# A change to a kernel

A Trainium2 kernel in raw Bass. Each change is traced through the code before it is run; then its result is given, and at the end why.

## The inputs

From the reference program:

~~~python
kernel_name = 'mk_conv_preact_d2_conv_nchw256_r4_b4fd0d'
~~~

The reference program's inputs, by name, type and shape:

~~~text
x: float32 [8, 64, 24, 24]
L0_conv_w_off: float32 [128, 64, 3, 3]
L0_conv_gamma: float32 [64]
L0_conv_beta: float32 [64]
L0_conv_w_pw: float32 [64, 64]
L1_conv_w1: float32 [8, 64]
L1_conv_b1: float32 [8]
L1_conv_w2: float32 [64, 8]
L1_conv_b2: float32 [64]
~~~

## The kernel

This version passes the check below. Parts that the changes do not touch are left out, as marked.

~~~python
import concourse.bass as bass
from concourse import mybir
from contextlib import ExitStack
def deform_conv_then_covariance_attention(nc, x, w_off, gamma, beta, w_pw, w1, b1, w2, b2, out):
    f32 = mybir.dt.float32
    i32 = mybir.dt.int32
    u32 = mybir.dt.uint32
    ALU = mybir.AluOpType
    ACT = mybir.ActivationFunctionType
    AXX = mybir.AxisListType.X
    MAX = bass.bass_isa.ReduceOp.max
    P = 128
    B, C, H, W = x.shape
    HID = w1.shape[0]
    T = B // 2
    PIX = H * W
    HH = H // 2
    Q = HH * W
    GR = W + 4
    GN = GR * GR
    GW = GR * (GR + 1)
    MR, MC = HH + 2, W + 2
    NP = HH // 2
    BANK = 512
    TP = Q // 3
    UNITS = 3 * T
    MAGIC = 1.5 * 2.0 ** 23
    ITERS = 5
    OUT_DVE = (0, 2)
    OUT_ACT = (1, 3)
    EPS = 1e-5
    TWO_BITS = 0x40000000
    STATS = 6
    x_pair = x.rearrange("(t par) c h w -> (par c) t (h w)", par=2)
    out_pair = out.rearrange("(t par) c h w -> (par c) t (h w)", par=2)
    w_off_rows = w_off.rearrange("(c par) i kh kw -> par c (i kh kw)", par=2)
    ctx = ExitStack()
    with ctx:
        def sb(name, shape, dt=f32):
            return ctx.enter_context(nc.sbuf_tensor(name, shape, dt))
        def sem(name):
            return ctx.enter_context(nc.semaphore(name))
# ... lines 43 to 68 left out
        iotaq = sb("position", [P, B, Q])
        iotag = sb("map_coordinate", [P, W])
        f_row0 = sb("offset_row_base", [P, 1])
        chan = sb("channel", [P, 1])
        rowcol0 = sb("first_row_col", [P, 2])
# ... lines 74 to 82 left out
        far = sb("largest_abs_offset", [P, B, Q])
# ... lines 84 to 86 left out
        vd = sb("row_difference", [P, Q])
        xd = sb("sampled", [P, B, Q])
        top8 = sb("top8", [P, 8])
        at8 = sb("at8", [P, 8], u32)
        zero = sb("zero", [P, 1])
        count = sb("far_count", [P, 1])
        most = sb("far_images_and_places_max", [1, 1])
        rounds_max = sb("rounds_max", [P, 1])
        mosti = sb("rounds_max_int", [P, 1], i32)
        signs = sb("image_excess_signs", [P, B])
        excess = sb("image_excess", [P, B])
        weight64 = sb("image_times_channels", [P, B])
        counts = sb("far_images_and_places", [P, 3])
        spare = sb("spare", [P, Q])
        found = sb("found", [P, 8])
        slp = sb("first_slot_place", [P, 4])
        slrc = sb("first_slot_row_col", [P, 2])
        stent = sb("first_slot_tents", [P, 2, W])
        sw = sb("first_slot_weights", [P, H, W])
        mask = sb("slot_mask", [P, B, Q])
        sl = sb("slot_scalars", [P, 8])
        slr = sb("slot_row_col", [P, 2])
        gidx = sb("gather_rows", [P, 2], u32)
# ... lines 110 to 137 left out
        S = sb("ns_s", [P, T, C])
        X = sb("ns_u_and_factor", [P, T, 1 + C])
# ... lines 140 to 145 left out
        yo = sb("result", [P, B, Q])
        gmap_d = nc.dram_tensor("gmap_scratch", [B * C, GN], f32).ap()
        off_d = nc.dram_tensor("offset_scratch", [P * B * Q, 2], f32).ap()
        off_dv = off_d.rearrange("(p b q) k -> p b (q k)", p=P, b=B)
        ps = ctx.enter_context(nc.psum_tensor("ps", [P, 8, BANK], f32))
        pstat = ps[:, 4, :]
        NS_HALF = ((0, T // 2), (T // 2, T))
        Q_BANK, S_BANK = (2, 3), (6, 7)
        XT_BANK = (0, 1, 2, 3, 5, 6)
        XT_ACT = (1, 3, 5)
        NAT_BANK = (5, 0, 1)
# ... lines 157 to 159 left out
        places = pstat[:, 224:224 + Q]
# ... lines 161 to 165 left out
        dve_steps = sem("dve_steps")
# ... lines 167 to 193 left out
        off_saved = sem("offsets_in_dram")
# ... lines 195 to 206 left out
        places_ps = sem("far_places_in_psum")
        counts_ok = sem("far_images_and_places_counted")
        counts_ps = sem("far_counts_in_psum")
        most_ok = sem("most_far_counts_ready")
        zeroed = sem("far_samples_zeroed")
        sums_ok = sem("bn_sums_ready")
        count_ok = sem("far_count_ready")
        rounds_max_ok = sem("far_count_max_ready")
        rounds_ok = sem("rounds_ready")
        rows_ok = sem("gather_rows_ready")
        slot_map_in = sem("slot_map_in")
        slot_off_in = sem("slot_offset_in")
        slot_rc_ok = sem("first_slot_row_col_ready")
        tents_ok = sem("first_slot_tents_ready")
        bn_mv = sem("bn_moments_ready")
        bn_ps = sem("bn_channel_in_psum")
        bn_v = sem("bn_var_ready")
        bn_sd = sem("bn_std_ready")
        bn_ok = sem("bn_scale_ready")
# ... lines 226 to 263 left out
        class Steps:
            def __init__(self, eng, s, base=0, carrier=None):
                self.eng, self.s, self.base, self.n, self.carrier = eng, s, base, 0, carrier
            def then(self, ins):
                self.n = self.n + 1
                ins.then_inc(self.s, 1)
            def wait(self):
                self.eng.wait_ge(self.s, self.base + self.n)
                if self.carrier is not None:
                    self.eng.sem_inc(self.carrier, 1)
            def link(self, ins):
                self.then(ins)
                self.wait()
        def interior(b, p0, r0, c0):
            return gmap[p0:p0 + C, b, 0:GN].rearrange("p (r k) -> p r k", k=GR)[:, r0:r0 + H, c0:c0 + W]
        def conv_window(image_map, first, pairs):
            win = image_map[:, first:first + 2 * GR * pairs].rearrange("p (m k) -> p m k", k=2 * GR)
            return win[:, :, 0:2 * (GR - 2)].rearrange("p m (a k) -> p m a k", a=2)[:, :, :, 0:W]
        def windows(ap, n, step):
            return bass.AP(ap.tensor, ap.offset, [list(ap.ap[0]), [step, n]] + [list(d) for d in ap.ap[1:]])
        def a_level(g):
            t0, t1 = NS_HALF[g]
            return ps[:, Q_BANK[g], 0:(t1 - t0) * (1 + C)].rearrange("p (t c) -> p t c", c=1 + C)
        def b_level(g):
            t0, t1 = NS_HALF[g]
            return ps[:, S_BANK[g], 0:(t1 - t0) * (1 + C)].rearrange("p (t c) -> p t c", c=1 + C)
        def rows(ap):
            return ap.rearrange("p (r k) -> p r k", k=W)
        def rows3(ap):
            return ap.rearrange("p d (r k) -> p d r k", k=W)
        chans, place, in_seven, at_seven, at_first, code = (found[:, j:j + 1] for j in range(6))
        def x_unit(u, first, cols):
            at = 2 * P * (u % 2) + first
            return ps[0:TP, XT_BANK[u // 2], at:at + cols]
        def xt_group(g):
            return xt[:, 2 * g:2 * g + 2].rearrange("p u h c -> p (u h c)"), ps[0:TP, XT_BANK[g], 0:4 * P]
        yot, x1t = (ap[:].rearrange("p (t a) q -> p t (a q)", a=2) for ap in (yo, x1))
        block = ctx.enter_context(nc.Block())
        @block.sync
        def _(sp):
# ... lines 304 to 307 left out
            def copy_half_map(b):
                for hh in range(2):
                    first = GR * (1 + HH * hh) + 1
                    sp.dma_start(hmap[C * hh:C * hh + C, b].rearrange("p r k -> p (r k)"),
                                 gmap[0:C, b, first:first + MR * GR]).then_inc(half_map_in[b], 16)
            def save_map(b):
                sp.dma_start(gmap_d[bass.ds(b * C, C), :], gmap[0:C, b, 0:GN]).then_inc(gmap_saved, 16)
            def save_offsets(b):
                sp.wait_ge(off_ok, b + 1)
                sp.dma_start(off_dv[:, b, :], off[:, b].rearrange("p q k -> p (q k)")).then_inc(off_saved, 16)
            sp.wait_ge(gm_ok, 1)
            copy_half_map(0)
# ... lines 320 to 333 left out
            sp.wait_ge(gmap_saved, 16 * B)
            sp.wait_ge(off_saved, 16 * B)
            sp.wait_ge(out_done, 16 * T)
        @block.gpsimd
        def _(pool):
            steps = Steps(pool, pool_steps)
            nc.gpsimd.memset(gmap[:, :, 0:2 * GR + 2], 0.0).then_inc(maps_zero, 1)
            nc.gpsimd.memset(gmap[:, :, (H + 1) * GR + 2:GW], 0.0).then_inc(maps_zero, 1)
            nc.gpsimd.memset(windows(gmap[:, :, 3 * GR - 2:3 * GR + 2], H - 1, GR), 0.0).then_inc(maps_zero, 1)
            whole = dict(allow_small_or_imprecise_dtypes=True)
            steps.link(nc.gpsimd.iota(iotaq[:], [[1, B * Q]], base=0, channel_multiplier=0, **whole))
            steps.link(nc.gpsimd.iota(iotag[:], [[1, W]], base=1, channel_multiplier=0, **whole))
            steps.link(nc.gpsimd.iota(f_row0[:], [[0, 1]], base=0, channel_multiplier=B * Q, **whole))
            steps.link(nc.gpsimd.iota(rowcol0[:, 1:2], [[0, 1]], base=1, channel_multiplier=0, **whole))
            for hh in range(2):
                half = slice(C * hh, C * hh + C)
                steps.link(nc.gpsimd.iota(chan[half], [[0, 1]], base=0, channel_multiplier=1, **whole))
                steps.link(nc.gpsimd.iota(rowcol0[half, 0:1], [[0, 1]], base=1 + HH * hh, channel_multiplier=0,
                                          **whole))
# ... lines 353 to 356 left out
            pool.sem_inc(positions_ok, 1)
            pool.wait_ge(wpn_zero, 1)
            for hh in range(2):
                half = slice(C * hh, C * hh + C)
                pool.dma_start(wpn[half, half], w_pw).then_inc(small_in, 16)
                pool.dma_start(w1n[:, hh, :], w1).then_inc(small_in, 16)
                pool.dma_start(w2n[half, :], w2).then_inc(small_in, 16)
                pool.dma_start(gb[half, 0:1], gamma.rearrange("(c k) -> c k", k=1)).then_inc(small_in, 16)
                pool.dma_start(gb[half, 1:2], beta.rearrange("(c k) -> c k", k=1)).then_inc(small_in, 16)
                pool.dma_start(b2s[half, :], b2.rearrange("(c k) -> c k", k=1)).then_inc(small_in, 16)
            pool.dma_start(b1s[:], b1.rearrange("(c k) -> c k", k=1)).then_inc(small_in, 16)
            def gather_map():
                nc.gpsimd.indirect_dma_start(slm[:].rearrange("p r k -> p (r k)"), None, gmap_d,
                                             bass.IndirectOffsetOnAxis(gidx[:, 1:2], 0)).then_inc(slot_map_in, 16)
            def gather_offset():
                nc.gpsimd.indirect_dma_start(slo[:], None, off_d, bass.IndirectOffsetOnAxis(gidx[:, 0:1], 0)
                                             ).then_inc(slot_off_in, 16)
            pool.wait_ge(gmap_saved, 16 * B)
            pool.wait_ge(rows_ok, 1)
            gather_map()
            pool.wait_ge(off_saved, 16 * B)
            pool.wait_ge(rows_ok, 2)
            gather_offset()
            g = nc.gpsimd
            ch, at, q, row = (slp[:, j:j + 1] for j in range(4))
            steps.then(g.tensor_scalar(ch, in_seven, chans, -float(Q) / C, ALU.max, ALU.mult))
            steps.link(g.tensor_scalar(at, at_seven, at_first, None, ALU.max))
            steps.link(g.tensor_scalar(q, ch, at, None, ALU.add))
            steps.link(g.tensor_scalar(row, q, 1.0 / W, 0.5 / W - 0.5, ALU.mult, ALU.add))
            steps.link(g.tensor_scalar(slrc[:, 0:1], row, MAGIC, MAGIC, ALU.add, ALU.subtract))
            steps.link(g.tensor_scalar(slrc[:, 1:2], slrc[:, 0:1], -float(W), q, ALU.mult, ALU.add))
            steps.link(g.tensor_tensor(slrc[:], slrc[:], rowcol0[:], ALU.add))
            pool.wait_ge(slot_off_in, 16)
            steps.link(g.tensor_tensor(slrc[:], slrc[:], slo[:], ALU.add))
            g.tensor_scalar(slrc[:], slrc[:], 0.0, float(H + 1), ALU.max, ALU.min).then_inc(slot_rc_ok, 1)
            pool.wait_ge(most_ok, 1)
            more = nc.gpsimd.value_load(most[0:1, :].bitcast(i32))
            with nc.gpsimd.If(more > TWO_BITS):
                pool.wait_ge(count_ok, 1)
                nc.gpsimd.partition_all_reduce(rounds_max[:], count[:], P, MAX).then_inc(rounds_max_ok, 1)
                pool.wait_ge(rounds_ok, 1)
                rounds = nc.gpsimd.value_load(mosti[0:1, :])
                with nc.gpsimd.Fori(0, rounds) as n:
                    pool.wait_ge(rows_ok, n + 3)
                    pool.sem_inc(pool_held, 1)
                    gather_map()
                    gather_offset()
        @block.scalar
        def _(act):
            for par in range(2):
                act.dma_start(wn[C * par:C * par + C, :], w_off_rows[par]).then_inc(w_in, 16)
            def gn1_std(g, t0, t1):
                act.wait_ge(gn1_v, g)
                nc.scalar.activation(v1[:, t0:t1], v1[:, t0:t1], ACT.Sqrt, bias=eps[:]).then_inc(gn1_sd, 1)
            def normalised(b):
                t, src = b // 2, slice(C * (b % 2), C * (b % 2) + C)
                full = xp_[src, t, :].rearrange("p (r k) -> p r k", k=W)
                return full, dict(func=ACT.Identity, bias=nb1[src, t:t + 1], scale=r1[src, t:t + 1])
            def fill_gmap(b):
                if b == 0:
                    act.wait_ge(maps_zero, 3)
                full, gn = normalised(b)
                nc.scalar.activation(interior(b, 0, 2, 2), full, **gn).then_inc(gm_ok, 1)
            def left_differences(b, par):
                act.wait_ge(dx_ok, b + 1)
                if b >= 2:
                    act.wait_ge(image_done, b)
                nc.scalar.copy(rows3(hrow[:, par]), windows(dx[:, par, 0:HH, 0:W], 3, MC - 1)).then_inc(left_ok, 1)
                if b >= 2:
                    act.wait_ge(along, 4 * (b - 2) + 4)
                nc.scalar.copy(rows(mrow[:, par]), hmap[:, b, 0:HH, 1:1 + W]).then_inc(above_ok, 1)
            def positive_parts(b, par):
                act.wait_ge(conv_ok, b + 1)
                if b >= 2:
                    act.wait_ge(chosen, 2 * (b - 2) + 2)
                kq = ps[:, 2 * par:2 * par + 2, 0:Q].rearrange("p a (m k) -> p k a m", k=2)
                nc.scalar.activation(pos[:, par].rearrange("p k (a m) -> p k a m", a=2), kq,
                                     ACT.Relu).then_inc(pos_ok, 1)
            def save_offsets(b, par):
                flat = off[:, b].rearrange("p q k -> p (q k)")
                nc.scalar.copy(flat.rearrange("p (k n) -> p k n", k=2),
                               ps[:, 2 * par:2 * par + 2, 0:Q]).then_inc(off_ok, 1)
            def abs_parts(b, par):
                act.wait_ge(off_ok, b + 1)
                if b >= 2:
                    act.wait_ge(across, 2 * (b - 2) + 2)
                nc.scalar.activation(ab[:, par], off[:, b].rearrange("p q k -> p k q"), ACT.Abs).then_inc(abs_ok, 1)
            def far_mask(b):
                act.wait_ge(far_ok, b + 1)
                nc.scalar.activation(mask[:, b], far[:, b], ACT.Relu, bias=neg1[:],
                                     accum_out=excess[:, b:b + 1]).then_inc(mask_ok, 1)
            gn1_std(1, 0, 1)
            act.wait_ge(gn1_ok, 1)
            fill_gmap(0)
            fill_gmap(1)
            act.wait_ge(wtrans, 2)
            nc.scalar.copy(wt[:, 3:6, :].rearrange("p a n -> p (a n)"), ps[:, 6, 0:3 * P]).then_inc(singles_ok, 1)
            for b in range(B):
                if b == 0:
# ... lines 456 to 476 left out
            nc.scalar.copy(w1t[:], ps[:, 7, P:P + HID])
            nc.scalar.copy(w2t[:], ps[0:HID, 7, 2 * P:3 * P]).then_inc(wready, 1)
            nc.scalar.activation(xmean[:], mv1[:, :, 0], ACT.Identity, scale=-1.0).then_inc(act_steps, 1)
            act.wait_ge(act_steps, 1)
            def center_x(t):
                nc.scalar.activation(xp_[:, t], xp_[:, t], ACT.Identity, bias=xmean[:, t:t + 1]).then_inc(xc_ok, 1)
            for t in range(2):
                center_x(t)
            act.wait_ge(places_ps, 1)
            act.wait_ge(rows_ok, 1)
            nc.scalar.activation(xr[:, 0], places, ACT.Sign, accum_out=counts[:, 1:2])
            nc.scalar.activation(xr[:, 1], mask[:, B - 1], ACT.Sign, accum_out=counts[:, 2:3]).then_inc(counts_ok, 1)
            def sum_of_squares(g, b0, b1):
                act.wait_ge(zeroed, g + 1)
                nc.scalar.activation(x1[:, b0:b1], xd[:, b0:b1], ACT.Square,
                                     accum_out=sums[:, g, 1:2]).then_inc(sums_ok, 1)
            sum_of_squares(0, 0, STATS)
            for t in range(2, T):
                center_x(t)
            act.wait_ge(positions_ok, 1)
            act.wait_ge(slot_rc_ok, 1)
            for k in range(2):
                last = nc.scalar.activation(stent[:, k], iotag[:], ACT.Abs, bias=slrc[:, k:k + 1], scale=-1.0)
            last.then_inc(act_steps, 1)
            act.wait_ge(act_steps, 2)
            nc.scalar.activation(stent[:], stent[:], ACT.Relu, bias=1.0, scale=-1.0).then_inc(tents_ok, 1)
            sum_of_squares(1, STATS, B)
            act.wait_ge(bn_v, 1)
            nc.scalar.activation(bnv[:, 0:1], bnv[:, 0:1], ACT.Sqrt, bias=eps[:], scale=-1.0).then_inc(bn_sd, 1)
            act.wait_ge(bn_ok, 1)
            for b in range(0, B, 2):
                act.wait_ge(slot_put, b // 2 + 2)
                nc.scalar.activation(xr[:, b:b + 2, :], xd[:, b:b + 2, :], ACT.Relu, bias=bnv[:, 3:4],
                                     scale=bnv[:, 1:2]).then_inc(xr_ok, 1)
            for g in XT_ACT:
                act.wait_ge(pw_ok, g + 1)
                nc.scalar.copy(*xt_group(g)).then_inc(xt_act, 1)
            def copy_natural(j):
                act.wait_ge(nat_ps, j + 1)
                nc.scalar.copy(x1[:, j], ps[:, NAT_BANK[j % 3], 0:Q]).then_inc(nat_ok, 1)
            act.wait_ge(gn2_vps, 1)
            nc.scalar.activation(sd3[:], pstat[:, 48:48 + T], ACT.Sqrt, bias=eps[:], scale=0.5).then_inc(gn2_sd, 1)
            for j in range(5):
                copy_natural(j)
            act.wait_ge(rtr_ok, 1)
            nc.scalar.activation(snorm[:], tr[:], ACT.Sqrt, scale=1.0 / PIX).then_inc(sn_ok, 1)
            nc.scalar.preload_act_table(ACT.Sigmoid)
            for k in range(ITERS - 1):
# ... lines 525 to 535 left out
            nc.scalar.activation(hd[:], pstat[0:HID, 256:256 + B].rearrange("p (a n) -> p a n", a=2), ACT.Relu,
                                 bias=b1s[:]).then_inc(hid_ok, 1)
            act.wait_ge(att_ps, 1)
            for par in range(2):
# ... lines 540 to 543 left out
            for t in OUT_ACT:
                nc.scalar.activation(yot[:, t], x1t[:, t], ACT.Identity, bias=c1[:, t:t + 1],
                                     scale=s1[:, t:t + 1]).then_inc(yo_ok[1], 1)
        @block.tensor
        def _(pe):
            mm = nc.tensor.matmul
            def stay_busy(n, bank):
                for _ in range(n):
                    mm(ps[:, bank, 0:P], ident[:], ident[:], start=True, stop=True)
            def gn1_group(g, t0, t1):
                pe.wait_ge(gn1_mv, g)
                n = 2 * (t1 - t0)
                rhs = mv1[:, t0:t1, :].rearrange("p t k -> p (t k)")
                mm(pstat[:, 2 * t0:2 * t0 + n], pairm[:], rhs, start=True, stop=True).then_inc(gn1_ps, 1)
# ... lines 558 to 564 left out
            taps = wn[:].rearrange("p (i k) -> p k i", k=9)
            def tap_to(rows, bank, at, k):
                return mm(ps[rows, bank, P * at:P * at + P], taps[:, k, :], ident[:], start=True, stop=True)
            lower, upper = slice(0, C), slice(C, P)
            for at, (first, second) in enumerate(((0, 3), (1, 4), (2, 5), (6, 6), (7, 7), (8, 8))):
                tap_to(lower, 5 + at // 3, at % 3, first)
                last = tap_to(upper, 5 + at // 3, at % 3, second)
                if at % 3 == 2:
                    last.then_inc(wtrans, 1)
            def conv(b, par, between=None):
                pe.wait_ge(gm_ok, b + 1)
                if b:
# ... lines 577 to 580 left out
                def tile(par_out, chunk, rows, slot, first, start, stop):
                    out = slice(C * par_out, C * par_out + C)
                    at = first + 2 * GR * (NP * chunk + 1 - par_out)
                    return mm(ps[out, 2 * par + chunk, 0:Q], wt[rows, slot, out], conv_window(gmap[rows, b], at, NP),
                              start=start, stop=stop)
# ... lines 586 to 607 left out
            def start_unit(u):
                t, k = divmod(u, 3)
                pe.wait_ge(xc_ok, t + 1)
                for hh in range(2):
                    at = Q * hh + TP * k
                    mm(x_unit(u, P * hh, P), xp_[:, t, at:at + TP], ident[:], start=(u % 2 == 0 and hh == 0), stop=False)
            def finish_group(g):
                for u in range(2 * g, 2 * g + 2):
                    t, k = divmod(u, 3)
                    pe.wait_ge(xr_ok, t + 1)
                    for par in range(2):
                        out = x_unit(u, 0, 2 * P).rearrange("p (h a c) -> p a h c", h=2, a=2)[:, par]
                        last = mm(out, xr[:, 2 * t + par, TP * k:TP * k + TP], wpt[:], start=False,
                                  stop=(u % 2 == 1 and par == 1))
                last.then_inc(pw_ok, 1)
# ... lines 623 to 642 left out
            def covariance(t):
                group = (3 * t + 2) // 2
                pe.wait_ge(xt_act, sum(g <= group for g in XT_ACT))
                pe.wait_ge(xt_dve, sum(g <= group for g in range(len(XT_BANK)) if g not in XT_ACT))
                for k in range(3):
                    for hh in range(2):
                        for par in range(2):
                            m = xt[:, 3 * t + k, hh, C * par:C * par + C]
                            mm(pcov[C * par:C * par + C, t], m, m, start=(t == 0 and k == 0 and hh == 0), stop=False)
            def remove_means(t):
                pe.wait_ge(apart_ok, 1)
                for par in range(2):
                    last = mm(pcov[C * par:C * par + C, t], sapart[:, 2 * t + par], srn[:], start=False, stop=(t == T - 1))
                return last
            def natural(j):
                if j >= 3:
                    pe.wait_ge(nat_ok, j - 2)
                t, hh = divmod(j, 2)
                for k in range(3):
                    last = nc.tensor.transpose(ps[:, NAT_BANK[j % 3], TP * k:TP * k + TP], xt[:, 3 * t + k, hh],
                                               ident[0:TP, 0:TP])
                last.then_inc(nat_ps, 1)
# ... lines 665 to 693 left out
            def products(g, out, left, right):
                t0, t1 = NS_HALF[g]
                for t in range(t0, t1):
                    for par in range(2):
                        h = slice(C * par, C * par + C)
                        last = mm(out[h, t - t0], left[h, t], right[h, t], start=True, stop=True)
                return last
# ... lines 701 to 729 left out
        def _(dve):
# ... lines 731 to 745 left out
            def later_constants():
                v.memset(wpn[:], 0.0).then_inc(wpn_zero, 1)
                v.memset(vv[:], 0.0)
                v.memset(X[:, :, 0:1], 1.0)
                v.memset(zero[:], 0.0)
                v.memset(neg1[:], -1.0).then_inc(image_done, 1)
            def over(m, k):
                g = m[:].rearrange("p (g k) -> p g k", k=k)
                return [g[:, :, j:j + 1].broadcast_to([P, P // k, k]) for j in range(k)]
            dve.wait_ge(consts, 1)
            v.tensor_tensor(pairm[:].rearrange("p (g k) -> p g k", k=2), *over(ident, 2), ALU.add).then_inc(mats, 1)
            def sum_of_halves():
                idh = ident[:].rearrange("p (h c) -> p h c", h=2)
                h0, h1 = (idh[:, j:j + 1, :].broadcast_to([P, 2, C]) for j in range(2))
                v.tensor_tensor(halfs[:].rearrange("p (h c) -> p h c", h=2), h0, h1, ALU.add).then_inc(halfs_ok, 1)
            def late_constants():
                link(v.tensor_tensor(id64[:], ident[:, 0:C], ident[:, C:P], ALU.add))
                then(v.tensor_scalar(id15[:], id64[:], 1.5, None, ALU.mult))
                dve.wait_ge(wready, 1)
                v.tensor_tensor(wst[:], wpt[:, 0:C], wpt[:, C:P], ALU.add).then_inc(wst_ok, 1)
            def gn1_mean_var(t0, t1):
                for t in range(t0, t1):
                    dve.wait_ge(x_in[t], 16)
                    for k in range(2):
                        then(v.bn_stats(st1[:, t, k, :], xp_[:, t, Q * k:Q * k + Q]))
                wait()
                for t in range(t0, t1):
                    last = v.bn_aggr(mv1[:, t, :], st1[:, t].rearrange("p a n -> p (a n)"))
                last.then_inc(gn1_mv, 1)
            def gn1_scale(g, t0, t1):
                dve.wait_ge(gn1_ps, g)
                view = pstat[:, 0:2 * T].rearrange("p (t k) -> p t k", t=T)[:, t0:t1, :]
                dev = dev1[:, t0:t1]
                link(v.scalar_tensor_tensor(dev, view[:, :, 0], -0.5, mv1[:, t0:t1, 0], ALU.mult, ALU.add))
                link(v.tensor_tensor(dev, dev, dev, ALU.mult))
                v.scalar_tensor_tensor(v1[:, t0:t1], view[:, :, 1], 0.5, dev, ALU.mult, ALU.add).then_inc(gn1_v, 1)
                dve.wait_ge(gn1_sd, g)
                link(v.reciprocal(r1[:, t0:t1], v1[:, t0:t1]))
                v.scalar_tensor_tensor(nb1[:, t0:t1], view[:, :, 0], -0.5, r1[:, t0:t1], ALU.mult,
                                       ALU.mult).then_inc(gn1_ok, 1)
# ... lines 786 to 791 left out
            dve.wait_ge(wtrans, 1)
            v.tensor_copy(wt[:, 0:3, :].rearrange("p a n -> p (a n)"), ps[:, 5, 0:3 * P]).then_inc(pairs_ok, 1)
            later_constants()
            gn1_mean_var(1, T)
            def differences(b, par):
                dve.wait_ge(half_map_in[b], 32)
                v.tensor_tensor(dx[:, par], hmap[:, b, :, 1:MC], hmap[:, b, :, 0:MC - 1],
                                ALU.subtract).then_inc(dx_ok, 1)
            def image_step(b, par, ahead=True, current=True, before=True, between=None):
                h, g = hrow[:, par], hrow[:, 1 - par]
                if ahead:
                    if before:
                        dve.wait_ge(along, 4 * b - 3)
                    differences(b + 1, 1 - par)
                def largest_offset():
                    dve.wait_ge(abs_ok, b + 1)
                    v.tensor_tensor(far[:, b], ab[:, par, 0], ab[:, par, 1], ALU.max).then_inc(far_ok, 1)
                if current and b:
                    largest_offset()
                if before:
                    dve.wait_ge(along, 4 * b)
                    v.tensor_tensor(vd[:], g[:, 0], g[:, 1], ALU.subtract).then_inc(across, 1)
                if current:
                    dve.wait_ge(left_ok, b + 1)
                    dve.wait_ge(pos_ok, b + 1)
                    right = windows(dx[:, par, 0:HH, 1:1 + W], 3, MC - 1)
                    v.copy_predicated(rows3(h), windows(rows(pos[:, par, 1, :]), 3, 0).bitcast(i32),
                                      right).then_inc(along, 1)
                if before:
                    dve.wait_ge(across, 2 * b - 1)
                    v.tensor_tensor(vd[:], vd[:], ab[:, 1 - par, 0], ALU.mult).then_inc(across, 1)
                if between is not None:
                    between()
                if current:
                    dve.wait_ge(along, 4 * b + 1)
                    v.copy_predicated(h[:, 0], pos[:, par, 0, :].bitcast(i32), h[:, 2]).then_inc(chosen, 1)
                    dve.wait_ge(above_ok, b + 1)
                    v.copy_predicated(rows(mrow[:, par]), rows(pos[:, par, 0, :]).bitcast(i32),
                                      hmap[:, b, 2:2 + HH, 1:1 + W]).then_inc(chosen, 1)
                    dve.wait_ge(chosen, 2 * b + 1)
                    dve.wait_ge(off_ok, b + 1)
                    v.tensor_tensor(h[:, 0:2], h[:, 0:2], windows(off[:, b, :, 1], 2, 0), ALU.mult).then_inc(along, 1)
                if before:
                    dve.wait_ge(across, 2 * b)
                    v.tensor_tensor(xd[:, b - 1], vd[:], g[:, 1], ALU.add).then_inc(image_done, 1)
                if current:
                    dve.wait_ge(along, 4 * b + 2)
                    v.tensor_tensor(rows(h[:, 1]), rows(h[:, 1]), hmap[:, b, 1:1 + HH, 1:1 + W],
                                    ALU.add).then_inc(along, 1)
                    dve.wait_ge(chosen, 2 * b + 2)
                    v.tensor_tensor(h[:, 0], h[:, 0], mrow[:, par], ALU.add).then_inc(along, 1)
                if b == 0:
                    largest_offset()
            def zero_far(g, b0, b1):
                v.scalar_tensor_tensor(xd[:, b0:b1], mask[:, b0:b1], 0.0, xd[:, b0:b1], ALU.is_equal, ALU.mult,
                                       accum_out=sums[:, g, 0:1]).then_inc(zeroed, 1)
            def locate_slot():
                dve.wait_ge(positions_ok, 1)
                dve.wait_ge(far_ok, B)
                then(v.scalar_tensor_tensor(spare[:], far[:, B - 1], 1.0, iotaq[:, B - 1], ALU.is_gt, ALU.mult,
                                            accum_out=code))
                dve.wait_ge(places_ps, 1)
                then(v.scalar_tensor_tensor(top8[:, 0:B - 1], excess[:, 0:B - 1], 0.0, weight64[:, 0:B - 1], ALU.is_gt,
                                            ALU.mult, accum_out=chans))
                link(v.scalar_tensor_tensor(yo[:, 0], places, 0.0, iotaq[:, 0], ALU.is_gt, ALU.mult, accum_out=place))
                then(v.tensor_scalar(in_seven, code, 0.0, float(C * (B - 1)), ALU.is_gt, ALU.mult))
                then(v.tensor_scalar(chans, chans, float(C * (B - 1)), None, ALU.min))
                link(v.tensor_scalar(place, place, float(Q - 1), None, ALU.min))
                v.scalar_tensor_tensor(gidx[:, 1:2], in_seven, chans, chan[:], ALU.max, ALU.add).then_inc(rows_ok, 1)
                then(v.tensor_scalar(at_seven, code, float(B * Q - 1), None, ALU.min))
                link(v.scalar_tensor_tensor(at_first, chans, float(Q) / C, place, ALU.mult, ALU.add))
                v.scalar_tensor_tensor(gidx[:, 0:1], at_seven, at_first, f_row0[:], ALU.max, ALU.add).then_inc(rows_ok, 1)
                zero_far(0, 0, STATS)
            differences(0, 0)
            sum_of_halves()
            gn1_scale(2, 1, T)
            differences(1, 1)
            image_step(0, 0, ahead=False, before=False)
            for b in range(1, B - 1):
                image_step(b, b % 2)
            image_step(B - 1, 1, ahead=False, between=locate_slot)
            image_step(B, 0, ahead=False, current=False)
            dve.wait_ge(image_done, B + 1)
            dve.wait_ge(mask_ok, B)
            zero_far(1, STATS, B)
            xdf = xd[:].rearrange("p b q -> p (b q)")
            farf = far[:].rearrange("p b q -> p (b q)")
            maskf = mask[:].rearrange("p b q -> p (b q)")
            iotaf = iotaq[:].rearrange("p b q -> p (b q)")
            at, row, col, img, rr = (sl[:, j:j + 1] for j in range(5))
            def find_slot(steps):
                link, then = steps.link, steps.then
                for dst, by, mark in ((row, W, then), (img, Q, link)):
                    mark(v.tensor_scalar(dst, at, 1.0 / by, 0.5 / by - 0.5, ALU.mult, ALU.add))
                for dst, mark in ((row, then), (img, link)):
                    mark(v.tensor_scalar(dst, dst, MAGIC, MAGIC, ALU.add, ALU.subtract))
                v.tensor_tensor(gidx[:, 0:1], at, f_row0[:], ALU.add)
                v.scalar_tensor_tensor(gidx[:, 1:2], img, float(C), chan[:], ALU.mult, ALU.add).then_inc(rows_ok, 1)
                then(v.tensor_scalar(maskf, iotaf, at, None, ALU.is_equal))
                then(v.scalar_tensor_tensor(slr[:, 0:1], img, -float(HH), row, ALU.mult, ALU.add))
                link(v.scalar_tensor_tensor(slr[:, 1:2], row, -float(W), at, ALU.mult, ALU.add))
                link(v.tensor_tensor(slr[:], slr[:], rowcol0[:], ALU.add))
            def sample_slot(n, steps):
                link = steps.link
                dve.wait_ge(slot_off_in, 16 * n)
# ... lines 897 to 904 left out
                dve.wait_ge(slot_map_in, 16 * n)
                inner = slm[:, 2:2 + H, 2:2 + W]
                link(v.tensor_tensor(inner, inner, tent[:, 1:2, :].broadcast_to([P, H, W]), ALU.mult))
                link(v.reduce_sum(slrow[:], inner, AXX))
                link(v.scalar_tensor_tensor(spare[:, 0:W], slrow[:], 1.0, tent[:, 0, :], ALU.mult, ALU.mult,
                                            accum_out=slval[:]))
            dve.wait_ge(counts_ps, 1)
            v.reduce_max(most[:], ps[0:1, 7, 0:P], AXX).then_inc(most_ok, 1)
            late_constants()
            dve.wait_ge(most_ok, 1)
            more = v.value_load(most[0:1, :].bitcast(i32))
            with v.If(more > TWO_BITS):
                first = Steps(dve, after_steps)
                dve.wait_ge(slot_map_in, 16)
                dve.wait_ge(slot_rc_ok, 1)
                dve.wait_ge(sums_ok, 2)
                yof = yo[:].rearrange("p b q -> p (b q)")
                first.link(v.tensor_scalar(yof, farf, 1.0, None, ALU.is_gt))
                v.reduce_sum(count[:], yof, AXX).then_inc(count_ok, 1)
                dve.wait_ge(rounds_max_ok, 1)
                v.tensor_copy(mosti[:], rounds_max[:]).then_inc(rounds_ok, 1)
                dve.wait_ge(rounds_ok, 1)
                rounds = v.value_load(mosti[0:1, :])
                with v.Fori(0, rounds) as n:
                    PER = 21
# ... lines 930 to 956 left out
            def put_slot(b0, b1):
                v.copy_predicated(xd[:, b0:b1].rearrange("p b q -> p (b q)"),
                                  mask[:, b0:b1].rearrange("p b q -> p (b q)").bitcast(i32),
                                  slval[:].broadcast_to([P, (b1 - b0) * Q])).then_inc(slot_put, 1)
# ... lines 961 to 972 left out
            def copy_group(g):
                dve.wait_ge(pw_ok, g + 1)
                v.tensor_copy(*xt_group(g)).then_inc(xt_dve, 1)
            def relu_sums(j):
                dve.wait_ge(xr_ok, j + 1)
                v.reduce_sum(rsum[:, 2 * j:2 * j + 2], xr[:, 2 * j:2 * j + 2], AXX).then_inc(rs_ok, 1)
            copy_group(0)
            relu_sums(0)
            relu_sums(1)
            copy_group(2)
            relu_sums(2)
            copy_group(4)
            relu_sums(3)
            dve.wait_ge(sums_ps, 1)
            srow = pstat[0:B, 64:64 + C]
            v.tensor_scalar(srn[:], srow, -1.0 / PIX, None, ALU.mult)
            v.tensor_tensor(sapart[:], windows(srow, B, 0), ident[0:B, 0:B].unsqueeze(2).broadcast_to([B, B, C]),
                            ALU.mult).then_inc(apart_ok, 1)
# ... lines 991 to 1047 left out
_INS = ['x', 'L0_conv_w_off', 'L0_conv_gamma', 'L0_conv_beta', 'L0_conv_w_pw',
        'L1_conv_w1', 'L1_conv_b1', 'L1_conv_w2', 'L1_conv_b2']
_OUTS = [((8, 64, 24, 24), 'float32')]
def kernel(**inputs):
# ... lines 1052 to 1057 left out
    for name in _INS:
        a = _np.ascontiguousarray(inputs[name])
        arrays[f"in_{name}_dram"] = a
        args.append(nc.dram_tensor(f"in_{name}_dram", a.shape, _mybir.dt.from_np(a.dtype), kind="ExternalInput").ap())
    for i, (shape, dtype) in enumerate(_OUTS):
        dt = _mybir.dt.from_np(_np.dtype(dtype))
        args.append(nc.dram_tensor(f"out_{i}_dram", shape, dt, kind="ExternalOutput").ap())
# ... lines 1065 to 1068 left out
~~~

## The check

Each version is built for the chip and then run in the instruction-level simulator with its race detector on. The run must end, and the outputs must be finite and agree with the reference within bounds. A version can fail by a data race, a semaphore race, a deadlock, NaN or inf, wrong values, a read of memory that it has not written, or a refusal by the build. The simulator fills memory that was never written with NaN and refuses most reads of bytes that still belong to an earlier tile. The race detector takes semaphore waits and drains, with what follows from them, as order. Queue order serves between TensorE's matmuls and transposes, except in the row-tile case below; on another engine it does not order a compute instruction's write after an earlier compute instruction's read, whatever the distance. It also counts as data races, when nothing orders them, two engines on one PSUM bank and 32-partition quadrant, reads included; two matmuls from different row tiles of one tiling mode into one bank and quadrant; and two Pool instructions in which different Q7 cores both read or both write the same 16 partitions, the cores being counted from each operand's start partition. A wait on an engine's compute instruction covers its earlier compute instructions. Most reads of SBUF or PSUM bytes last written under another tensor's name are refused, padding included.

## Change 1, to the kernel above

~~~diff
--- before.py
+++ after.py
@@ -29,7 +29,7 @@
     OUT_DVE = (0, 2)
     OUT_ACT = (1, 3)
     EPS = 1e-5
-    TWO_BITS = 0x40000000
+    HALF_BITS = 0x3F000000
     STATS = 6
     x_pair = x.rearrange("(t par) c h w -> (par c) t (h w)", par=2)
     out_pair = out.rearrange("(t par) c h w -> (par c) t (h w)", par=2)
@@ -90,7 +90,8 @@
         at8 = sb("at8", [P, 8], u32)
         zero = sb("zero", [P, 1])
         count = sb("far_count", [P, 1])
-        most = sb("far_images_and_places_max", [1, 1])
+        most = sb("far_images_and_places_beyond_two", [1, 1])
+        mostrow = sb("far_images_and_places_beyond_two_by_row", [1, P])
         rounds_max = sb("rounds_max", [P, 1])
         mosti = sb("rounds_max_int", [P, 1], i32)
         signs = sb("image_excess_signs", [P, B])
@@ -100,6 +101,7 @@
         spare = sb("spare", [P, Q])
         found = sb("found", [P, 8])
         slp = sb("first_slot_place", [P, 4])
+        place_const = sb("first_slot_place_constants", [P, 5])
         slrc = sb("first_slot_row_col", [P, 2])
         stent = sb("first_slot_tents", [P, 2, W])
         sw = sb("first_slot_weights", [P, H, W])
@@ -216,6 +218,9 @@
         rows_ok = sem("gather_rows_ready")
         slot_map_in = sem("slot_map_in")
         slot_off_in = sem("slot_offset_in")
+        place_const_ok = sem("first_slot_place_constants_ready")
+        place_steps = sem("first_slot_place_steps")
+        place_ok = sem("first_slot_place_ready")
         slot_rc_ok = sem("first_slot_row_col_ready")
         tents_ok = sem("first_slot_tents_ready")
         bn_mv = sem("bn_moments_ready")
@@ -291,7 +296,10 @@
             return ap.rearrange("p (r k) -> p r k", k=W)
         def rows3(ap):
             return ap.rearrange("p d (r k) -> p d r k", k=W)
-        chans, place, in_seven, at_seven, at_first, code = (found[:, j:j + 1] for j in range(6))
+        chans, place, in_seven, image_row, offset_row, code = (found[:, j:j + 1] for j in range(6))
+        in_half, first_row, at_W, row_bias, column_bias = (slp[:, 0:1], slp[:, 1:2], slp[:, 2:3], place_const[:, 0:1],
+                                                           place_const[:, 1:2])
+        magic, minus_magic, minus_two = (place_const[:, j:j + 1] for j in range(2, 5))
         def x_unit(u, first, cols):
             at = 2 * P * (u % 2) + first
             return ps[0:TP, XT_BANK[u // 2], at:at + cols]
@@ -343,7 +351,7 @@
             whole = dict(allow_small_or_imprecise_dtypes=True)
             steps.link(nc.gpsimd.iota(iotaq[:], [[1, B * Q]], base=0, channel_multiplier=0, **whole))
             steps.link(nc.gpsimd.iota(iotag[:], [[1, W]], base=1, channel_multiplier=0, **whole))
-            steps.link(nc.gpsimd.iota(f_row0[:], [[0, 1]], base=0, channel_multiplier=B * Q, **whole))
+            steps.link(nc.gpsimd.iota(f_row0[:], [[0, 1]], base=-1, channel_multiplier=B * Q, **whole))
             steps.link(nc.gpsimd.iota(rowcol0[:, 1:2], [[0, 1]], base=1, channel_multiplier=0, **whole))
             for hh in range(2):
                 half = slice(C * hh, C * hh + C)
@@ -365,33 +373,32 @@
                 pool.dma_start(gb[half, 1:2], beta.rearrange("(c k) -> c k", k=1)).then_inc(small_in, 16)
                 pool.dma_start(b2s[half, :], b2.rearrange("(c k) -> c k", k=1)).then_inc(small_in, 16)
             pool.dma_start(b1s[:], b1.rearrange("(c k) -> c k", k=1)).then_inc(small_in, 16)
+            nc.gpsimd.tensor_scalar(row_bias, rowcol0[:, 0:1], 1.0, -0.5 - 0.5 / W, ALU.mult,
+                                    ALU.add).then_inc(place_const_ok, 1)
+            nc.gpsimd.tensor_scalar(column_bias, rowcol0[:, 0:1], float(W), None, ALU.mult).then_inc(place_const_ok, 1)
+            nc.gpsimd.memset(magic, MAGIC).then_inc(place_const_ok, 1)
+            nc.gpsimd.memset(minus_magic, -MAGIC).then_inc(place_const_ok, 1)
+            nc.gpsimd.memset(minus_two, -2.0).then_inc(place_const_ok, 1)
             def gather_map():
                 nc.gpsimd.indirect_dma_start(slm[:].rearrange("p r k -> p (r k)"), None, gmap_d,
                                              bass.IndirectOffsetOnAxis(gidx[:, 1:2], 0)).then_inc(slot_map_in, 16)
             def gather_offset():
                 nc.gpsimd.indirect_dma_start(slo[:], None, off_d, bass.IndirectOffsetOnAxis(gidx[:, 0:1], 0)
                                              ).then_inc(slot_off_in, 16)
+            pool.wait_ge(off_saved, 16 * B)
+            pool.wait_ge(rows_ok, 1)
+            gather_offset()
             pool.wait_ge(gmap_saved, 16 * B)
-            pool.wait_ge(rows_ok, 1)
+            pool.wait_ge(rows_ok, 2)
             gather_map()
-            pool.wait_ge(off_saved, 16 * B)
-            pool.wait_ge(rows_ok, 2)
-            gather_offset()
             g = nc.gpsimd
-            ch, at, q, row = (slp[:, j:j + 1] for j in range(4))
-            steps.then(g.tensor_scalar(ch, in_seven, chans, -float(Q) / C, ALU.max, ALU.mult))
-            steps.link(g.tensor_scalar(at, at_seven, at_first, None, ALU.max))
-            steps.link(g.tensor_scalar(q, ch, at, None, ALU.add))
-            steps.link(g.tensor_scalar(row, q, 1.0 / W, 0.5 / W - 0.5, ALU.mult, ALU.add))
-            steps.link(g.tensor_scalar(slrc[:, 0:1], row, MAGIC, MAGIC, ALU.add, ALU.subtract))
-            steps.link(g.tensor_scalar(slrc[:, 1:2], slrc[:, 0:1], -float(W), q, ALU.mult, ALU.add))
-            steps.link(g.tensor_tensor(slrc[:], slrc[:], rowcol0[:], ALU.add))
+            pool.wait_ge(place_ok, 1)
             pool.wait_ge(slot_off_in, 16)
             steps.link(g.tensor_tensor(slrc[:], slrc[:], slo[:], ALU.add))
             g.tensor_scalar(slrc[:], slrc[:], 0.0, float(H + 1), ALU.max, ALU.min).then_inc(slot_rc_ok, 1)
             pool.wait_ge(most_ok, 1)
             more = nc.gpsimd.value_load(most[0:1, :].bitcast(i32))
-            with nc.gpsimd.If(more > TWO_BITS):
+            with nc.gpsimd.If(more > HALF_BITS):
                 pool.wait_ge(count_ok, 1)
                 nc.gpsimd.partition_all_reduce(rounds_max[:], count[:], P, MAX).then_inc(rounds_max_ok, 1)
                 pool.wait_ge(rounds_ok, 1)
@@ -486,13 +493,23 @@
             act.wait_ge(rows_ok, 1)
             nc.scalar.activation(xr[:, 0], places, ACT.Sign, accum_out=counts[:, 1:2])
             nc.scalar.activation(xr[:, 1], mask[:, B - 1], ACT.Sign, accum_out=counts[:, 2:3]).then_inc(counts_ok, 1)
+            act.wait_ge(place_const_ok, 5)
+            slot_steps = Steps(act, place_steps)
+            slot_steps.then(nc.scalar.activation(in_half, place, ACT.Identity, bias=row_bias, scale=1.0 / W))
+            slot_steps.link(nc.scalar.activation(at_W, place, ACT.Identity, bias=column_bias))
+            slot_steps.link(nc.scalar.activation(first_row, in_half, ACT.Identity, bias=magic))
+            slot_steps.link(nc.scalar.activation(slrc[:, 0:1], first_row, ACT.Identity, bias=minus_magic))
+            nc.scalar.activation(slrc[:, 1:2], slrc[:, 0:1], ACT.Identity, bias=at_W,
+                                 scale=-float(W)).then_inc(place_ok, 1)
+            act.wait_ge(counts_ps, 1)
+            nc.scalar.activation(mostrow[:], ps[0:1, 7, 0:P], ACT.Relu, bias=minus_two[0:1],
+                                 accum_out=most[:]).then_inc(most_ok, 1)
             def sum_of_squares(g, b0, b1):
                 act.wait_ge(zeroed, g + 1)
                 nc.scalar.activation(x1[:, b0:b1], xd[:, b0:b1], ACT.Square,
                                      accum_out=sums[:, g, 1:2]).then_inc(sums_ok, 1)
             sum_of_squares(0, 0, STATS)
-            for t in range(2, T):
-                center_x(t)
+            center_x(2)
             act.wait_ge(positions_ok, 1)
             act.wait_ge(slot_rc_ok, 1)
             for k in range(2):
@@ -500,6 +517,7 @@
             last.then_inc(act_steps, 1)
             act.wait_ge(act_steps, 2)
             nc.scalar.activation(stent[:], stent[:], ACT.Relu, bias=1.0, scale=-1.0).then_inc(tents_ok, 1)
+            center_x(3)
             sum_of_squares(1, STATS, B)
             act.wait_ge(bn_v, 1)
             nc.scalar.activation(bnv[:, 0:1], bnv[:, 0:1], ACT.Sqrt, bias=eps[:], scale=-1.0).then_inc(bn_sd, 1)
@@ -848,19 +866,21 @@
             def locate_slot():
                 dve.wait_ge(positions_ok, 1)
                 dve.wait_ge(far_ok, B)
-                then(v.scalar_tensor_tensor(spare[:], far[:, B - 1], 1.0, iotaq[:, B - 1], ALU.is_gt, ALU.mult,
+                from_one = iotaq[:].rearrange("p b q -> p (b q)")[:, 1:1 + Q]
+                then(v.scalar_tensor_tensor(spare[:], far[:, B - 1], 1.0, from_one, ALU.is_gt, ALU.mult,
                                             accum_out=code))
                 dve.wait_ge(places_ps, 1)
                 then(v.scalar_tensor_tensor(top8[:, 0:B - 1], excess[:, 0:B - 1], 0.0, weight64[:, 0:B - 1], ALU.is_gt,
                                             ALU.mult, accum_out=chans))
-                link(v.scalar_tensor_tensor(yo[:, 0], places, 0.0, iotaq[:, 0], ALU.is_gt, ALU.mult, accum_out=place))
+                link(v.scalar_tensor_tensor(yo[:, 0], places, 0.0, from_one, ALU.is_gt, ALU.mult, accum_out=place))
                 then(v.tensor_scalar(in_seven, code, 0.0, float(C * (B - 1)), ALU.is_gt, ALU.mult))
                 then(v.tensor_scalar(chans, chans, float(C * (B - 1)), None, ALU.min))
-                link(v.tensor_scalar(place, place, float(Q - 1), None, ALU.min))
-                v.scalar_tensor_tensor(gidx[:, 1:2], in_seven, chans, chan[:], ALU.max, ALU.add).then_inc(rows_ok, 1)
-                then(v.tensor_scalar(at_seven, code, float(B * Q - 1), None, ALU.min))
-                link(v.scalar_tensor_tensor(at_first, chans, float(Q) / C, place, ALU.mult, ALU.add))
-                v.scalar_tensor_tensor(gidx[:, 0:1], at_seven, at_first, f_row0[:], ALU.max, ALU.add).then_inc(rows_ok, 1)
+                link(v.tensor_scalar(place, place, code, 1.0, ALU.add, ALU.max))
+                then(v.tensor_tensor(image_row, in_seven, chans, ALU.max))
+                link(v.scalar_tensor_tensor(offset_row, place, float(Q), f_row0[:], ALU.min, ALU.add))
+                v.scalar_tensor_tensor(gidx[:, 0:1], image_row, float(Q) / C, offset_row, ALU.mult,
+                                       ALU.add).then_inc(rows_ok, 1)
+                v.tensor_tensor(gidx[:, 1:2], image_row, chan[:], ALU.add).then_inc(rows_ok, 1)
                 zero_far(0, 0, STATS)
             differences(0, 0)
             sum_of_halves()
@@ -873,6 +893,8 @@
             image_step(B, 0, ahead=False, current=False)
             dve.wait_ge(image_done, B + 1)
             dve.wait_ge(mask_ok, B)
+            dve.wait_ge(most_ok, 1)
+            more = v.value_load(most[0:1, :].bitcast(i32))
             zero_far(1, STATS, B)
             xdf = xd[:].rearrange("p b q -> p (b q)")
             farf = far[:].rearrange("p b q -> p (b q)")
@@ -885,7 +907,7 @@
                     mark(v.tensor_scalar(dst, at, 1.0 / by, 0.5 / by - 0.5, ALU.mult, ALU.add))
                 for dst, mark in ((row, then), (img, link)):
                     mark(v.tensor_scalar(dst, dst, MAGIC, MAGIC, ALU.add, ALU.subtract))
-                v.tensor_tensor(gidx[:, 0:1], at, f_row0[:], ALU.add)
+                v.scalar_tensor_tensor(gidx[:, 0:1], at, 1.0, f_row0[:], ALU.add, ALU.add)
                 v.scalar_tensor_tensor(gidx[:, 1:2], img, float(C), chan[:], ALU.mult, ALU.add).then_inc(rows_ok, 1)
                 then(v.tensor_scalar(maskf, iotaf, at, None, ALU.is_equal))
                 then(v.scalar_tensor_tensor(slr[:, 0:1], img, -float(HH), row, ALU.mult, ALU.add))
@@ -908,12 +930,7 @@
                 link(v.reduce_sum(slrow[:], inner, AXX))
                 link(v.scalar_tensor_tensor(spare[:, 0:W], slrow[:], 1.0, tent[:, 0, :], ALU.mult, ALU.mult,
                                             accum_out=slval[:]))
-            dve.wait_ge(counts_ps, 1)
-            v.reduce_max(most[:], ps[0:1, 7, 0:P], AXX).then_inc(most_ok, 1)
-            late_constants()
-            dve.wait_ge(most_ok, 1)
-            more = v.value_load(most[0:1, :].bitcast(i32))
-            with v.If(more > TWO_BITS):
+            with v.If(more > HALF_BITS):
                 first = Steps(dve, after_steps)
                 dve.wait_ge(slot_map_in, 16)
                 dve.wait_ge(slot_rc_ok, 1)
@@ -981,6 +998,7 @@
             relu_sums(1)
             copy_group(2)
             relu_sums(2)
+            late_constants()
             copy_group(4)
             relu_sums(3)
             dve.wait_ge(sums_ps, 1)
~~~

### Trace

1. The diff, hunk by hunk.
 - `TWO_BITS` becomes `HALF_BITS` = 0x3F000000.
 - `mostrow` [1,P] and `place_const` [P,5] are added: about 532 bytes per partition.
 - Semaphores `place_const_ok`, `place_steps`, `place_ok` are added.
 - Columns of `found` and `slp` are renamed.
 - `f_row0` gets base -1.
 - Pool: five constant writes, the two gathers swapped, the place arithmetic removed.
 - ACT: five place activations, a Relu over `ps[0:1, 7, 0:P]` into `most`, `center_x(3)` moved later.
 - DVE: `locate_slot` rewritten, the `most` wait and load moved before `zero_far(1, STATS, B)`, `find_slot` adds 1, `late_constants()` moved after `relu_sums(2)`.

2. Index arithmetic. `from_one` is elements 1..288 of the flat `iotaq`, so place q gives q+1, inside 2304 elements. With nothing far, `place` = max(0+0, 1) = 1, `image_row` = 0, and `gidx[:, 0]` = 0 + 1 + (2304p - 1) = 2304p. For image 3, place 100: `chans` 192, times 4.5 is 864, plus 101 - 1, giving 964 + 2304p, as b·288 + q requires. For image 7, place 0: `code` = 1 > 0, `in_seven` = 448, row 2016 + 2304p. The maximum is 2303 + 2304·127, in bounds and exact in fp32. The map row is `image_row + chan`. In `find_slot`, at + 1 + `f_row0` restores the old value.

3. Row and column. `row_bias` = r0 - 0.5 - 0.5/24, so `in_half` = (q+0.5)/24 - 0.5 + r0. At q=0 the part beside r0 is -0.479, at q=23 +0.479, at q=287 11.479; adding `magic` rounds them to 0, 0 and 11. The intermediate is stored as fp32 in `first_row`, so the rounding takes place. `at_W` = q + 1 + 24·r0; minus 24·(row + r0) leaves col + 1. That equals the old sum with `rowcol0`, whose second column is 1.

4. Is an unclamped `place` harmful? Only `offset_row` takes the minimum with Q. The ACT path sees a larger value only if several places are far; Pool then clamps `slrc` to 0..25, so values stay finite, and that case should go to the `If` loop. With a single far place `place + code` has one non-zero term.

5. The flag. The row in bank 7 was tested by maximum > 2.0. Now each entry becomes relu(n - 2), summed. Per-partition counts come from signs and are whole numbers, so the sum is 0 or at least 1, and the bits of 1.0 exceed 0x3F000000. The same cases take the branch. The matmul forming the row is left out, but its result is unchanged.

6. DVE order in `locate_slot`. The `link` on the accumulation into `place` waits for `code` and `chans` too. The next `link` covers `in_seven`, `chans` and the new `place`; the third covers `image_row` and `offset_row`. `gidx[:, 0:1]` gives `rows_ok` 1, `gidx[:, 1:2]` gives 2. Pool's `wait_ge(rows_ok, 1)` then `gather_offset()`, and 2 then `gather_map()`, match the columns. The two columns are different bytes.

7. Who writes what ACT reads? `place`: last written before a `link` that precedes `rows_ok` 1, which ACT waits for. `place_const`: five Pool instructions each increment `place_const_ok`; ACT waits for 5. Their input `rowcol0` was written by linked iotas, so Pool's cores are ordered. `place_steps` goes 2, 3, 4 with a wait after each dependent stage: `in_half` before `first_row`, that before `slrc[:, 0:1]`, and that and `at_W` before `slrc[:, 1:2]`. The last increments `place_ok`; Pool waits for it and for `slot_off_in` 16 before adding `slo`. Closed.

8. Operands. ACT may read PSUM, and an fp32 bias [1,1] on partition 0 matches the [1,P] row. The Skill lists Identity and Relu among functions; the Trainium skill says cheap ones such as relu and identity sit in every table set. Pool's new operands are all SBUF.

9. Bank 7. Did the reader's move from DVE to ACT open a collision with PE? ACT reads after `counts_ps`. Any later PE write ordered by DVE progress past the load stays behind `dve.wait_ge(most_ok, 1)`; one ordered by `xr_ok` follows ACT's read. PE's own sequence around it is left out, and nothing printed shows a write there in between.

10. Both consumers of `most` wait for `most_ok` 1, incremented once by the activation that carries the accumulator. No second increment is printed.

11. Deadlock. ACT now blocks on `counts_ps` before `center_x(2)` and `sum_of_squares(0, 0, STATS)`; DVE blocks on `most_ok` before `zero_far(1, ...)`. A cycle needs PE to require `xc_ok` 3 or a BN sum before the counts matmul; that order is left out, and the printed lines show `center_x` 0 and 1 and `counts_ok` available beforehand. Pool's `slot_rc_ok` needs `place_ok`, issued before ACT waits for `slot_rc_ok`, and DVE rows, issued inside step B-1. `center_x(3)` follows the tents, which need neither PE units nor `zero_far(1, ...)`. No cycle appears.

12. Removed waits. The old self-wait on `most_ok` and the `link` of `late_constants` also ordered DVE after `zero_far(1, ...)`. In the branch, `sums_ok` 2 takes over: ACT's second sum waits for `zeroed` 2. Without the branch, what covers it is not printed: the moments code is left out. ACT's second sum, which itself follows `zeroed` 2, gates anything waiting for `sums_ok` 2.

13. `late_constants` later: `wready` long precedes it. DVE's last waits before it are `pw_ok` 1 and 3 and `xr_ok` 1 to 3. `wst` is not printed as a need of `finish_group`, which uses `wpt`; `sums_ps` is awaited after it. `id64` is linked before `id15` reads it. Uses of `wst`, `id64` and `id15` are left out.

14. Weighing: every value traced agrees with the old one, and each new buffer is written before reading. The riskiest new access is ACT's read of `ps[0:1, 7, 0:P]`, closed by `act.wait_ge(counts_ps, 1)` and, towards later writers, by `dve.wait_ge(most_ok, 1)`. The remaining doubt is the unprinted PE order. The forecast is a pass.

Verdict before the run: it passes the check (chance of passing: 81 in 100).

### Result

The version passed the check. It also gave the right result on a Trainium2 chip.

## Why change 1 passed

A near version failed with a data race:

~~~text
PsumBankConflict: PSUM bank conflict (core 0): Activation READ(ps) and the earlier DVE READ(ps) both use PSUM bank 4, partitions 0-31, and nothing orders them: the earlier instruction is DVE instruction #153 and engine Activation is only synchronized with DVE instructions through #147.
[cut]
~~~

From that version to this one:

~~~diff
--- before.py
+++ after.py
@@ -491,7 +491,7 @@
                 center_x(t)
             act.wait_ge(places_ps, 1)
+            act.wait_ge(rows_ok, 1)
             nc.scalar.activation(xr[:, 0], places, ACT.Sign, accum_out=counts[:, 1:2])
             nc.scalar.activation(xr[:, 1], mask[:, B - 1], ACT.Sign, accum_out=counts[:, 2:3]).then_inc(counts_ok, 1)
-            act.wait_ge(rows_ok, 1)
             act.wait_ge(place_const_ok, 5)
             slot_steps = Steps(act, place_steps)
~~~

The easiest place to break was PSUM bank 4. `places` is a slice of `pstat`, that is `ps[:, 4, :]`, and two engines read it: DVE in `v.scalar_tensor_tensor(yo[:, 0], places, 0.0, from_one, ...)` and ACT in `nc.scalar.activation(xr[:, 0], places, ACT.Sign, ...)`. `act.wait_ge(places_ps, 1)` only shows that the data is there, so both reads could run at once.

The line that keeps them apart is `act.wait_ge(rows_ok, 1)`, placed before the Sign. The change rewires what raises `rows_ok` first: it is now the write of `gidx[:, 0:1]`. That write still follows the `link` on the DVE read of `places`, so ACT's wait covers the read.

The near version ran both Sign activations before this wait. Its message names an ACT read and DVE instruction #153, both in bank 4, partitions 0-31, with ACT synchronized only through #147. The likely pair is the two reads of `places`.

The rule comes from the check and the PSUM skill page, which agree: two engines in one bank and quadrant collide, reads included. The near version on a chip: not run. The kernel before the change had the same wait in the same place, fed by the write of `gidx[:, 1:2]`.

The trace in hindsight. The forecast was right. Steps 2, 3, 5, 6 and 7 decided it: indices, rounding, flag and the order of each new ACT operand. Recounted, 964, 2016, -0.479, 11.479, the `place_steps` values 2, 3, 4 and the 532 bytes all hold. 

The reasons are incomplete. Bank 4 was never tested: step 7 uses `rows_ok` 1 only for the bytes of `place`, and step 14 ranks the bank 7 read as riskiest. Steps 9, 11, 12 and 13 rested partly on left-out lines. The pass settles, for the simulated run, that the unseen PE order makes no collision in bank 7 and no deadlock; the chip run gave the right result. Whether these inputs entered the `If` branch is not shown.

To carry over. When a change moves which instruction raises a semaphore, or moves a wait past PSUM reads, check that every pair of engines reading one bank and quadrant is still ordered. A wait for the data to arrive does not order two readers.
